# A change to a kernel

A Trainium2 kernel in raw Bass. Each change is traced through the code before it is run; then its result is given, and at the end why.

## The inputs

The reference program's inputs, by name, type and shape:

~~~text
x: float32 [6250, 256]
src: int32 [100000]
dst: int32 [100000]
edge_attr_64: float32 [100000, 64]
L0_gnn_W1: float32 [256, 576]
L0_gnn_b1: float32 [256]
L0_gnn_W2: float32 [256, 256]
L0_gnn_b2: float32 [256]
L0_gnn_W_ih: float32 [768, 256]
L0_gnn_b_ih: float32 [768]
L0_gnn_W_hh: float32 [768, 256]
L0_gnn_b_hh: float32 [768]
L1_gnn_W_u: float32 [8, 256]
L1_gnn_b_u: float32 [8]
L1_gnn_W_v: float32 [8, 256]
~~~

## The kernel

This version passes the check below. Parts that the changes do not touch are left out, as marked.

~~~python
import concourse.bass as bass
from concourse import mybir
from contextlib import ExitStack
F32 = mybir.dt.float32
I32 = mybir.dt.int32
BF16 = mybir.dt.bfloat16
ALU = mybir.AluOpType
ACT = mybir.ActivationFunctionType
AX = mybir.AxisListType
P = 128
N, E, H, ED, NH = 6250, 100000, 256, 64, 8
NB = -(-N // P)
NP = NB * P
PAD = NP - 1
HALF = 8
GROUP = 2 * HALF
NG = -(-E // (P * GROUP))
NT = NG * GROUP
NTX = NT + 2 * GROUP
HC = H // P
CH = 7
CQ = NT // CH
UNR = 7
NI = NB // UNR
NTAB = 2
SROWS = NP + 5 * P
SPIECE = SROWS // P // (NI - 1) * (H + 1)
UW = H + 1
XW = H + NH
XT = 880
XG = XT // GROUP
XC = 8
XQ = XT // XC
BT = NB + 1
EPS = 1e-5
SLOPE = 0.2
LOW = -1e30
NSPLIT = 3
WIN = 2
PACK = 4
# ... lines 41 to 46 stand in the diff
assert NB == NG
assert XT >= NT + 2 * NB - 2 and XT % GROUP == 0 and XT == XC * XQ and XQ <= P and GROUP % (PAIR * PACK) == 0
assert NB % UNR == 0 and NT % CH == 0
def flat(ap):
    return ap.rearrange("p o n -> p (o n)")
def nth(i, j):
    return i * UNR + (j + 1)
def pipeline(engine, stages):
    def one_pass(i, first):
        for j in range(UNR):
            for behind, stage in stages:
                if j >= behind:
                    stage(i, j - behind)
                elif not first:
                    stage(i - 1, UNR + j - behind)
    one_pass(0, True)
    with engine.Fori(1, NI) as i:
        one_pass(i, False)
    for j in range(UNR, UNR + max(behind for behind, _ in stages)):
        for behind, stage in stages:
            if 0 <= j - behind < UNR:
                stage(NI - 1, j - behind)
class Mem:
    def __init__(self, nc, stack, prefix=""):
        self.nc, self.stack, self.prefix, self.sems = nc, stack, prefix, []
    def sb(self, name, shape, dt=F32):
        return self.stack.enter_context(self.nc.sbuf_tensor(self.prefix + name, shape, dt))
    def ps(self, name, shape, dt=F32):
        return self.stack.enter_context(self.nc.psum_tensor(self.prefix + name, shape, dt))
    def sem(self, name):
        self.sems.append(self.stack.enter_context(self.nc.semaphore(self.prefix + name)))
        return self.sems[-1]
    def clear_sems(self):
        with self.nc.Block() as block:
            @block.gpsimd
            def _(pool):
# ... lines 83 to 86 left out
    def link(self, instruction):
        self.n += 1
        instruction.then_inc(self.sem, 1)
        self.engine.wait_ge(self.sem, self.base + self.n)
# ... lines 91 to 94 left out
def running_sums(nc, chain, a, b, width):
    d = 1
    while d < width:
        chain.link(nc.vector.tensor_copy(b[:, 0:d], a[:, 0:d]))
        chain.link(nc.vector.tensor_tensor(b[:, d:width], a[:, d:width], a[:, 0:width - d], ALU.add))
        a, b, d = b, a, 2 * d
    return a
def split_float(nc, chain, source, rest, parts):
    chain.link(nc.vector.tensor_copy(parts[0], source))
    chain.link(nc.vector.tensor_tensor(rest, source, parts[0], ALU.subtract))
    chain.link(nc.vector.tensor_copy(parts[1], rest))
    chain.link(nc.vector.tensor_tensor(parts[2], rest, parts[1], ALU.subtract))
def unpack(nc, word):
    return [nc.s_assert_within((word // 64 ** n) % 64, 0, NB - 1,
                               skip_runtime_bounds_check_because="a rank is below the number of nodes") for n in range(PACK)]
# ... lines 110 to 115 left out
def setup_phase(nc, K, D, A):
# ... lines 117 to 121 left out
    with ExitStack() as st:
# ... lines 123 to 152 left out
        ones = m.sb("ones", [P, P])
# ... lines 154 to 158 left out
        before = m.sb("before", [CQ, CH])
# ... lines 160 to 179 left out
        sums = [m.sb(f"sums{i}", [P, NB]) for i in range(2)]
# ... lines 181 to 197 left out
        crossed = [m.sb(f"crossed{i}", [P, NB]) for i in range(2)]
# ... lines 199 to 208 left out
        odd = m.sb("odd", [P, NB])
# ... lines 210 to 226 left out
        w1_in, weights_in, bias_in = m.sem("w1_in"), m.sem("weights_in"), m.sem("bias_in")
        consts, masks, floats, rows_out = m.sem("consts"), m.sem("masks"), m.sem("floats"), m.sem("rows_out")
        dst_out = m.sem("dst_out")
        turned, kept, dve_step = m.sem("turned"), m.sem("kept"), m.sem("dve_step")
        x_in = [m.sem(f"x_in{j}") for j in range(UNR)]
        x_turned, xT_ready, ab_done = m.sem("x_turned"), m.sem("xT_ready"), m.sem("ab_done")
        a_ready, b_ready, parts_ready = m.sem("a_ready"), m.sem("b_ready"), m.sem("parts_ready")
# ... lines 234 to 243 left out
        first_jobs, jobs = [], []
        for o in range(HC):
# ... lines 246 to 249 left out
            jobs.append((w1c2[:, o, :], K["W1cT"][:, cols]))
        for o in range(3 * HC):
            for k in range(HC):
                jobs.append((whh[:, o, k * P:(k + 1) * P], K["WhhT"][:, k, o * P:(o + 1) * P]))
                jobs.append((wih[:, o, k * P:(k + 1) * P], wihT[:, k, o * P:(o + 1) * P]))
        jobs += [(wuv[:, k * P:(k + 1) * P], K["WuvT"][:, k, :]) for k in range(HC)]
        FJ, JOBS = len(first_jobs), len(first_jobs) + len(jobs)
# ... lines 257 to 265 left out
        def _(sp):
# ... lines 267 to 273 left out
                sp.dma_start(rawi[name][0:tail, CH - 1, :],
                             e[whole:whole + tail * P].rearrange("(q p) -> q p", p=P)).then_inc(sem, 16)
                sp.dma_start(rawi[name][tail:tail + 1, CH - 1, 0:rest],
                             e[whole + tail * P:E].rearrange("(q p) -> q p", q=1)).then_inc(sem, 16)
            sp.wait_ge(consts, 1)
            load_edges("dst", dst_in)
            sp.wait_ge(consts, 2)
            e = A["dst"]
            sp.dma_start(previ[0:1, 0, 1:P], e[0:P - 1].rearrange("(q p) -> q p", q=1)).then_inc(prev_in, 16)
            sp.dma_start(previ[1:CQ, 0, :], e[P - 1:CQ * P - 1].rearrange("(q p) -> q p", p=P)).then_inc(prev_in, 16)
            sp.dma_start(previ[:, 1:CH - 1, :],
                         e[CQ * P - 1:whole - 1].rearrange("(c q p) -> q c p", q=CQ, p=P)).then_inc(prev_in, 16)
            sp.dma_start(previ[0:tail, CH - 1, :],
                         e[whole - 1:whole + tail * P - 1].rearrange("(q p) -> q p", p=P)).then_inc(prev_in, 16)
            sp.dma_start(previ[tail:tail + 1, CH - 1, 0:rest + 1],
                         e[whole + tail * P - 1:E].rearrange("(q p) -> q p", q=1)).then_inc(prev_in, 16)
            sp.wait_ge(consts, 3)
            load_edges("src", src_in)
            sp.dma_start(w1[:, :, :], A["W1"].rearrange("(o p) k -> p o k", p=P)).then_inc(w1_in, 16)
            for b in range(UNR):
                sp.dma_start(xs[:, b, :], A["x"][b * P:(b + 1) * P, :]).then_inc(x_in[b], 16)
            def table_part(n, source):
                sp.dma_start(D["EX"][:, n * P:(n + 1) * P].rearrange("(c q) p -> q c p", q=CQ), source).then_inc(x_table_out, 16)
            sp.wait_ge(marked, 1)
            table_part(0, prev[:, :, :])
            table_part(1, rawf["src"][:, :, :])
            table_part(2, rawf["dst"][:, :, :])
            def load_x(b):
                count = min(P, N - b * P)
                sp.wait_ge(x_turned, b - UNR + 1)
                sp.dma_start(xs[0:count, b % UNR, :], A["x"][b * P:b * P + count, :]).then_inc(x_in[b % UNR], 16)
            def store_a(b):
                sp.wait_ge(a_ready, b + 1)
                sp.dma_start(D["A"][b * P:(b + 1) * P, :], a_rows[:, b % UNR, :]).then_inc(a_out[b % UNR], 16)
            for b in range(NB + 3):
                if b + UNR < NB:
# ... lines 310 to 323 stand in the diff
            sp.wait_ge(x_keys_ready, 1)
            sp.dma_start(D["lo_rows"].rearrange("(c q) p -> q c p", q=XQ), xlo[:, :, :]).then_inc(x_out, 16)
            sp.dma_start(D["flag_rows"].rearrange("(c q) p -> q c p", q=XQ), xrows[:, :, 0:P]).then_inc(x_out, 16)
            sp.wait_ge(x_keys_ready, 2)
            sp.dma_start(D["keys"].rearrange("k (c q) -> (k c) q", q=XQ), xkeysT[:, :]).then_inc(x_out, 16)
            sp.wait_ge(x_out, 48)
            for j in range(UNR):
                sp.wait_ge(a_out[j], 16 * NI)
        @blk.gpsimd
        def _(pool):
            for mat in (K["ident"], next_node, next_block):
                nc.gpsimd.memset(mat[:, :], 0.0).then_inc(masks, 1)
            for mat in (K["before"], upto, under):
                nc.gpsimd.memset(mat[:, :], 1.0).then_inc(masks, 1)
            nc.gpsimd.iota(node_i[:, :], pattern=[[P, NB]], base=0, channel_multiplier=1).then_inc(masks, 1)
            nc.gpsimd.iota(column_i[:, :], pattern=[[1, P]], base=0, channel_multiplier=0).then_inc(masks, 1)
            nc.gpsimd.iota(xnum_i[:, :], pattern=[[XQ, XC]], base=0, channel_multiplier=1).then_inc(masks, 1)
            pool.wait_ge(masks, 9)
            for mat, op, fill, base, step, sign in ((K["ident"], ALU.not_equal, 1.0, 0, -1, 1), (K["before"], ALU.is_gt, 0.0, 0, -1, 1),
                                                    (upto, ALU.is_ge, 0.0, 0, 1, -1), (under, ALU.is_gt, 0.0, 0, 1, -1),
                                                    (next_node, ALU.not_equal, 1.0, 1, -1, 1),
                                                    (next_block, ALU.not_equal, 1.0, 1 - P, -P, 1)):
                nc.gpsimd.affine_select(out=mat[:, :], in_=mat[:, :], compare_op=op, fill=fill, base=base,
                                        pattern=[[step, P]], channel_multiplier=sign).then_inc(masks, 1)
            pool.wait_ge(tiles_ready, 1)
            pool.wait_ge(dst_out, 32)
            pool.indirect_dma_start(first_rows[:, :], None, D["dst_rows"],
                                    bass.IndirectOffsetOnAxis(ap=first_tile_i[:, 0:1], axis=0)).then_inc(first_in, 16)
            for b in range(NB):
                if b % UNR == 0 and b >= KEPT * UNR:
                    pool.wait_ge(rows_done, b // UNR - KEPT + 1)
                pool.indirect_dma_start(rows[:, b % (KEPT * UNR), :], None, D["dst_rows"],
                                        bass.IndirectOffsetOnAxis(ap=tile_i[:, b:b + 1], axis=0)).then_inc(rows_in[b // UNR], 16)
            pool.wait_ge(x_mapped, 1)
            pool.wait_ge(x_table_out, 48)
            for c in range(XC):
# ... lines 360 to 373 left out
        def _(act):
# ... lines 375 to 381 left out
            act.dma_start(D["B"][NP:NP + P, :], zeros[:, 0:NSPLIT * H // 2].bitcast(BF16)).then_inc(rows_out, 16)
            act.dma_start(K["bgate"][:, 0:3 * H], A["b_ih"].partition_broadcast(P)).then_inc(bias_in, 16)
            act.dma_start(bhh[:, :], A["b_hh"][0:2 * H].partition_broadcast(P)).then_inc(bias_in, 16)
            act.dma_start(K["bgate"][:, 3 * H:4 * H], A["b_hh"][2 * H:3 * H].partition_broadcast(P)).then_inc(bias_in, 16)
            act.dma_start(K["bu"][:, :], A["b_u"].partition_broadcast(P)).then_inc(bias_in, 16)
            with nc.allow_non_contiguous_dma(reason="256 words over the partitions"):
                act.dma_start(b2col[:, :], A["b2"].rearrange("(o p) -> p o", p=P)).then_inc(bias_in, 16)
            def clear_sums(t, piece):
                v = D[f"S{t}"].rearrange("n w -> (n w)").rearrange("(p r w) -> p r w", p=P, w=SPIECE)
                act.dma_start(v[:, piece, :].rearrange("p (k w) -> p k w", w=ZW),
                              zeros[:, :].unsqueeze(1).to_broadcast([P, SPIECE // ZW, ZW])).then_inc(tables_clear, 16)
            def keep_job(n, target):
                act.wait_ge(turned, n + 1)
                rows_n, cols_n = target.shape
                nc.scalar.copy(target, psJ[n % 2][0:rows_n, 0:cols_n]).then_inc(kept, 1)
            def keep_xT(b):
                act.wait_ge(x_turned, b + 1)
                nc.scalar.copy(xT[:, b % FEW, :], psX[b % 2][:, 0:H]).then_inc(xT_ready, 1)
            def keep(b):
                act.wait_ge(b_ready, b + 1)
                if b >= UNR:
                    act.wait_ge(a_out[b % UNR], 16 * (b // UNR))
                nc.scalar.copy(a_rows[:, b % UNR, :], psA[b % 4][:, 0:H]).then_inc(a_ready, 1)
                if b >= RING:
                    act.wait_ge(b_out[b % RING], 16 * (b // RING))
                nc.scalar.copy(parts[:, b % RING, 0:H], b_rows[:, b % FEW, :]).then_inc(hi_ready, 1)
            def keep_mid(b):
                act.wait_ge(rest_ready, b + 1)
                nc.scalar.copy(parts[:, b % RING, H:2 * H], b_rest[:, b % FEW, :]).then_inc(mid_ready, 1)
            for n, (_, target) in enumerate(first_jobs):
                keep_job(n, target)
            pieces = NTAB * PIECES
            for b in range(NB + 4):
                if b < NB:
                    keep_xT(b)
                if 2 <= b < NB + 2:
# ... lines 418 to 423 stand in the diff
                if b == 5:
                    act.wait_ge(ask, 6)
                    act.dma_start(D["loc_rows"][0:NT, :].rearrange("(c q) p -> q c p", q=CQ), loc16[:, :, :]).then_inc(loc_out, 16)
                    act.dma_start(D["loc_rows"][NT:NTX, :], locpad[:, :]).then_inc(loc_out, 16)
                if b == 8:
                    act.wait_ge(ask, 7)
                    act.dma_start(D["blocks"].rearrange("(c n) o -> c (n o)", c=CH), word_i[:, :]).then_inc(words_out, 16)
# ... lines 431 to 438 stand in the diff
            act.wait_ge(rows_out, 48)
            act.wait_ge(loc_out, 32)
            act.wait_ge(words_in, 16)
        @blk.tensor
        def _(pe):
            def turn(source, target):
                nrows, ncols = source.shape
                return nc.tensor.transpose(target[0:ncols, 0:nrows], source, K["ident"][0:nrows, 0:nrows])
            def turn_job(n, source):
                if n >= 2:
                    pe.wait_ge(kept, n - 1)
                turn(source, psJ[n % 2]).then_inc(turned, 1)
            def turn_x(b):
                if b >= 2:
                    pe.wait_ge(xT_ready, b - 1)
                pe.wait_ge(x_in[b % UNR], 16 * (b // UNR + 1))
                for k in range(HC):
                    t = nc.tensor.transpose(psX[b % 2][:, k * P:(k + 1) * P], xs[:, b % UNR, k * P:(k + 1) * P], K["ident"][:, :])
                t.then_inc(x_turned, 1)
            def project(b):
                pe.wait_ge(xT_ready, b + 1)
                if b >= 4:
                    pe.wait_ge(a_ready, b - 3)
                for k in range(HC):
                    t = nc.tensor.matmul(psA[b % 4][:, :], xT[:, b % FEW, k * P:(k + 1) * P], W1abT[:, k, :],
                                         start=(k == 0), stop=(k == HC - 1))
                t.then_inc(ab_done, 1)
            pe.wait_ge(masks, 15)
            pe.wait_ge(ask, 1)
            for c in range(CH):
                nc.tensor.matmul(psR[:, 0:NB], hotp[:, c, :], hotb[:, c, :], start=(c == 0), stop=(c == CH - 1))
            for c in range(CH):
                t = nc.tensor.matmul(psK[0:BT, 0:1], less[:, c, :], ones[0:CQ, 0:1], start=(c == 0), stop=(c == CH - 1))
            t.then_inc(answer, 1)
            pe.wait_ge(ask, 2)
            nc.tensor.matmul(psR[:, 0:NB], upto[:, :], hist[:, :], start=True, stop=False)
            nc.tensor.matmul(psR[:, 0:NB], ones[:, :], sums[1][:, :], start=False, stop=True).then_inc(answer, 1)
            pe.wait_ge(ask, 3)
            for c in range(4):
                turn(fresh[:, c, :], psR[:, c * CQ:(c + 1) * CQ])
            for c in range(4, CH):
                t = turn(fresh[:, c, :], psK[:, (c - 4) * CQ:(c - 3) * CQ])
            t.then_inc(answer, 1)
            pe.wait_ge(w1_in, 16)
            for n, (source, _) in enumerate(first_jobs):
                turn_job(n, source)
            pe.wait_ge(kept, FJ)
            for b in range(NB + 1):
                if b < NB:
                    turn_x(b)
                if b >= 1:
                    project(b - 1)
                if b == 1:
                    pe.wait_ge(ask, 4)
                    for c in range(CH):
                        bank, at = (psR, c) if c < 4 else (psK, c - 4)
                        t = nc.tensor.matmul(bank[0:CQ, at * P:(at + 1) * P], freshT[:, c * CQ:(c + 1) * CQ], upto[:, :], start=True, stop=True)
                    t.then_inc(answer, 1)
                if b == 3:
                    pe.wait_ge(ask, 5)
                    nc.tensor.matmul(psR[0:CQ, 0:CH], under[0:CQ, 0:CQ], total[:, :], start=True, stop=False)
                    nc.tensor.matmul(psR[0:CQ, 0:CH], ones[0:CQ, 0:CQ], before[:, :], start=False, stop=True).then_inc(answer, 1)
                if b == 5:
                    pe.wait_ge(ask, 6)
                    turn(block[:, :], psK[:, 3 * CQ:4 * CQ]).then_inc(answer, 1)
                if b == 7:
                    pe.wait_ge(ask, 7)
                    for c in range(4):
                        turn(rawf["src"][:, c, :], psR[:, c * CQ:(c + 1) * CQ])
                    for c in range(4, CH):
                        t = turn(rawf["src"][:, c, :], psK[:, (c - 4) * CQ:(c - 3) * CQ])
                    t.then_inc(answer, 1)
                if b == 9:
# ... lines 512 to 517 stand in the diff
                    nc.tensor.matmul(psK[:, 1:NB], next_block[:, :], edges_to[:, 0:NB - 1], start=True, stop=True).then_inc(answer, 1)
                if b == SHIFT_AT + 1:
                    pe.wait_ge(ask, 10)
                    nc.tensor.matmul(psR[:, 0:NB], upto[:, :], any_in[:, :], start=True, stop=False)
                    nc.tensor.matmul(psR[:, 0:NB], ones[:, :], sums[1][:, :], start=False, stop=True)
                    nc.tensor.matmul(psK[:, 0:1], ones[:, :], sums[0][:, NB - 1:NB], start=True, stop=True).then_inc(answer, 1)
                if b == SHIFT_AT + 4:
                    pe.wait_ge(ask, 11)
                    for c in range(XC):
                        t = turn(xrows[:, c, P:2 * P], (psR if c < 4 else psK)[:, c % 4 * XQ:(c % 4 + 1) * XQ])
                    t.then_inc(answer, 1)
                if b == SHIFT_AT + 7:
                    pe.wait_ge(ask, 12)
                    for c in range(XC):
                        t = turn(xrows[:, c, 2 * P:3 * P], (psR if c < 4 else psK)[:, c % 4 * XQ:(c % 4 + 1) * XQ])
                    t.then_inc(answer, 1)
# ... lines 534 to 545 stand in the diff
                for k in range(HC):
                    t = nc.tensor.matmul(psJ[(JOBS + n) % 2][:, 0:HALF3], stationary[k], wihT[:, k, cols], start=(k == 0), stop=(k == HC - 1))
                t.then_inc(turned, 1)
        @blk.vector
        def _(dve):
            c = Chain(dve, dve_step)
            link = c.link
            def add_bias(b):
                if b >= FEW:
                    dve.wait_ge(rest_ready, b - FEW + 1)
                dve.wait_ge(ab_done, b + 1)
                nc.vector.tensor_tensor(b_rows[:, b % FEW, :], psA[b % 4][:, H:2 * H], bias1[:, :], ALU.add).then_inc(b_ready, 1)
            def leave_rest(b):
                if b >= FEW:
                    dve.wait_ge(parts_ready, b - FEW + 1)
                dve.wait_ge(hi_ready, b + 1)
                nc.vector.tensor_tensor(b_rest[:, b % FEW, :], b_rows[:, b % FEW, :], parts[:, b % RING, 0:H], ALU.subtract).then_inc(rest_ready, 1)
            def leave_low(b):
                dve.wait_ge(mid_ready, b + 1)
                nc.vector.tensor_tensor(parts[:, b % RING, 2 * H:3 * H], b_rest[:, b % FEW, :], parts[:, b % RING, H:2 * H],
                                        ALU.subtract).then_inc(parts_ready, 1)
            def passes(first, last):
                for b in range(first, last + 1):
                    if 1 <= b < NB + 1:
                        add_bias(b - 1)
                    if 3 <= b < NB + 3:
                        leave_rest(b - 3)
                    if b >= 5:
                        leave_low(b - 5)
            nc.vector.memset(rawi["dst"][:, :, :], PAD).then_inc(consts, 1)
            link(nc.vector.memset(previ[:, :, :], PAD))
            nc.vector.memset(previ[0:1, 0, 0:1], -1).then_inc(consts, 1)
            nc.vector.memset(rawi["src"][:, :, :], PAD).then_inc(consts, 1)
            nc.vector.memset(minus[:, :], -1.0)
            nc.vector.memset(padrow[:, :], float(PAD))
            nc.vector.memset(locpad[:, :], 0.0)
            nc.vector.memset(ones[:, :], 1.0)
            nc.vector.memset(K["eps"][:, :], EPS)
            nc.vector.memset(K["neghalf"][:, :], -0.5)
            nc.vector.memset(K["srcT"][:, NT:NTX], float(PAD))
            nc.vector.memset(K["blocks"][:, :], 0)
            nc.vector.memset(zeros[:, :], 0.0)
            dve.wait_ge(masks, 9)
            nc.vector.tensor_copy(xnum[:, :], xnum_i[:, :])
            nc.vector.tensor_copy(node[:, :], node_i[:, :])
            link(nc.vector.tensor_copy(column[:, :], column_i[:, :]))
            nc.vector.tensor_scalar(K["winid"][:, 0:1], node[:, 0:1], 0.0, None, ALU.add)
            nc.vector.tensor_scalar(K["winid"][:, 1:2], node[:, 0:1], float(P), None, ALU.add)
            nc.vector.tensor_scalar(K["spare"][:, :], node[:, 0:1], float(NP), None, ALU.add)
            nc.vector.tensor_scalar(limit[:, :], node[:, 0:1], float(P), None, ALU.mult)
            dve.wait_ge(dst_in, 48)
            nc.vector.tensor_copy(rawf["dst"][:, :, :], rawi["dst"][:, :, :]).then_inc(floats, 1)
            nc.vector.tensor_scalar(hi_i[:, :], rawi["dst"][:, :, 0], 7, None, ALU.arith_shift_right)
            link(nc.vector.tensor_scalar(lo_i[:, :], rawi["dst"][:, :, 0], P - 1, None, ALU.bitwise_and))
            nc.vector.tensor_copy(hi[:, :], hi_i[:, :])
            link(nc.vector.tensor_copy(lo[:, :], lo_i[:, :]))
            nc.vector.tensor_tensor(less[:, :, :], column[0:CQ, 0:BT].unsqueeze(1).to_broadcast([CQ, CH, BT]),
                                    hi[:, :].unsqueeze(2).to_broadcast([CQ, CH, BT]), ALU.is_gt)
            nc.vector.tensor_tensor(hotp[:, :, :], column[0:CQ, :].unsqueeze(1).to_broadcast([CQ, CH, P]),
                                    lo[:, :].unsqueeze(2).to_broadcast([CQ, CH, P]), ALU.is_equal)
            nc.vector.tensor_tensor(hotb[:, :, :], column[0:CQ, 0:NB].unsqueeze(1).to_broadcast([CQ, CH, NB]),
                                    hi[:, :].unsqueeze(2).to_broadcast([CQ, CH, NB]), ALU.is_equal).then_inc(ask, 1)
            dve.wait_ge(src_in, 48)
            nc.vector.tensor_copy(rawf["src"][:, :, :], rawi["src"][:, :, :]).then_inc(floats, 1)
            dve.wait_ge(prev_in, 80)
            link(nc.vector.tensor_copy(prev[:, :, :], previ[:, :, :]))
            dve.wait_ge(answer, 1)
# ... lines 613 to 621 stand in the diff
            link(nc.vector.tensor_tensor(fresh[:, :, :], rawf["dst"][:, :, :], prev[:, :, :], ALU.not_equal))
            dve.wait_ge(answer, 2)
            link(nc.vector.tensor_scalar(tile[:, :], psR[:, 0:NB], -1.0, 0.0, ALU.add, ALU.max))
            link(nc.vector.tensor_scalar(tile_i[:, :], tile[:, :], 1.0, None, ALU.add))
            dve.sem_inc(tiles_ready, 1)
            nc.vector.tensor_scalar(prev[:, :, :], fresh[:, :, :], LOW, None, ALU.mult).then_inc(marked, 1)
            dve.sem_inc(ask, 1)
            dve.wait_ge(answer, 3)
            nc.vector.tensor_copy(freshT[:, 0:4 * CQ], psR[:, 0:4 * CQ])
            nc.vector.tensor_copy(freshT[:, 4 * CQ:NT], psK[:, 0:3 * CQ]).then_inc(ask, 1)
            dve.wait_ge(bias_in, 96)
            nc.vector.tensor_copy(b2cols[:, :, :], b2col[:, :].unsqueeze(2).to_broadcast([P, HC, P])).then_inc(b2_ready, 1)
            nc.vector.tensor_tensor(K["bgate"][:, 0:2 * H], K["bgate"][:, 0:2 * H], bhh[:, :], ALU.add)
            passes(0, 1)
            dve.wait_ge(answer, 4)
            nc.vector.tensor_copy(count[:, 0:4, :], psR[0:CQ, :].rearrange("q (c p) -> q c p", p=P))
            link(nc.vector.tensor_copy(count[:, 4:CH, :], psK[0:CQ, 0:3 * P].rearrange("q (c p) -> q c p", p=P)))
            link(nc.vector.tensor_copy(total[:, :], count[:, :, P - 1]))
            link(nc.vector.tensor_copy(run[0][:, :], total[:, :]))
            run_to = running_sums(nc, c, run[0], run[1], CH)
            nc.vector.tensor_tensor(before[:, :], run_to[:, :], total[:, :], ALU.subtract).then_inc(ask, 1)
            passes(2, 3)
            dve.wait_ge(answer, 5)
            link(nc.vector.tensor_copy(total[:, :], psR[0:CQ, 0:CH]))
            link(nc.vector.tensor_tensor(rank0[:, :], total[:, :], fresh[:, :, 0], ALU.add))
            link(nc.vector.tensor_scalar(rank0_i[:, :], rank0[:, :], -1.0, None, ALU.add))
            link(nc.vector.tensor_scalar(hi_i[:, :], rank0_i[:, :], 7, None, ALU.arith_shift_right))
            link(nc.vector.tensor_scalar(block[:, :], hi_i[:, :], float(NB - 1), None, ALU.min))
            link(nc.vector.tensor_scalar(shift[:, :], block[:, :], -float(P), -1.0, ALU.mult, ALU.add))
            link(nc.vector.tensor_tensor(shift[:, :], shift[:, :], total[:, :], ALU.add))
            link(nc.vector.tensor_tensor(count[:, :, :], count[:, :, :], shift[:, :].unsqueeze(2).to_broadcast([CQ, CH, P]), ALU.add))
            nc.vector.tensor_copy(loc16[:, :, :], count[:, :, :]).then_inc(ask, 1)
            passes(4, 5)
            dve.wait_ge(answer, 6)
            link(nc.vector.tensor_copy(blockT[:, :, :], psK[0:CH, 3 * CQ:4 * CQ].rearrange("c (n k) -> c n k", k=PACK)))
            link(nc.vector.tensor_copy(word[:, :], blockT[:, :, PACK - 1]))
            for k in reversed(range(PACK - 1)):
                link(nc.vector.scalar_tensor_tensor(word[:, :], word[:, :], 64.0, blockT[:, :, k], ALU.mult, ALU.add))
            nc.vector.tensor_copy(word_i[:, :], word[:, :]).then_inc(ask, 1)
            passes(6, 7)
            dve.wait_ge(answer, 7)
            nc.vector.tensor_copy(K["srcT"][:, 0:4 * CQ], psR[:, 0:4 * CQ])
            link(nc.vector.tensor_copy(K["srcT"][:, 4 * CQ:NT], psK[:, 0:3 * CQ]))
            dve.wait_ge(first_in, 16)
            link(nc.vector.tensor_scalar(first_rows[:, :], first_rows[:, :], limit[0:BT, 0:1], None, ALU.is_lt))
            link(nc.vector.tensor_reduce(part_of[:, :], first_rows[:, :], AX.X, ALU.add))
            nc.vector.tensor_scalar(spread[:, 0, :], K["ident"][0:BT, 0:BT], first_tile[:, 0:1], None, ALU.mult)
            nc.vector.tensor_scalar(spread[:, 1, :], K["ident"][0:BT, 0:BT], part_of[:, 0:1], None, ALU.mult).then_inc(ask, 1)
            passes(8, 9)
            dve.wait_ge(answer, 8)
            link(nc.vector.tensor_scalar(whole[:, :], psR[:, BT:2 * BT], float(P), None, ALU.is_equal))
            nc.vector.tensor_tensor(begin_tile[:, :], psR[:, 0:BT], whole[:, :], ALU.add)
            link(nc.vector.scalar_tensor_tensor(begin_lane[:, :], whole[:, :], -float(P), psR[:, BT:2 * BT], ALU.mult, ALU.add))
            nc.vector.tensor_tensor(tiles_of[:, :], begin_tile[:, 1:BT], begin_tile[:, 0:NB], ALU.subtract)
            link(nc.vector.tensor_tensor(holds[:, :], begin_lane[:, 1:BT], begin_lane[:, 0:NB], ALU.subtract))
            link(nc.vector.scalar_tensor_tensor(holds[:, :], tiles_of[:, :], float(P), holds[:, :], ALU.mult, ALU.add))
            nc.vector.tensor_scalar(holds[:, :], holds[:, :], 0.0, None, ALU.is_gt)
            link(nc.vector.tensor_scalar(whole[:, 0:NB], begin_lane[:, 1:BT], 0.0, None, ALU.is_gt))
            link(nc.vector.tensor_tensor(tiles_of[:, :], tiles_of[:, :], whole[:, 0:NB], ALU.add))
            link(nc.vector.tensor_tensor(tiles_of[:, :], tiles_of[:, :], holds[:, :], ALU.mult))
            passes(10, 10)
            link(nc.vector.tensor_copy(odd_i[:, :], tiles_of[:, :]))
# ... lines 684 to 693 stand in the diff
            nc.vector.tensor_tensor(limits[:, :], offset[:, :], tiles_of[:, :], ALU.add)
            link(nc.vector.tensor_reduce(xblock[:, :], xhot[:, :, :], AX.X, ALU.add))
            link(nc.vector.tensor_tensor(offset[:, :], begin_tile[:, 0:NB], offset[:, :], ALU.subtract))
            def count_rows(k):
                at, held = slice(k * UNR, (k + 1) * UNR), slice(k % KEPT * UNR, (k % KEPT + 1) * UNR)
                dve.wait_ge(rows_in[k], 16 * UNR)
                link(nc.vector.tensor_tensor(rows[:, held, :], rows[:, held, :], node[:, at].unsqueeze(2).to_broadcast([P, UNR, P]), ALU.is_le))
                link(nc.vector.tensor_reduce(within[:, at], rows[:, held, :], AX.X, ALU.add))
                dve.sem_inc(rows_done, 1)
            def choose(values, target):
                link(nc.vector.tensor_tensor(xhot[:, :, :], column[0:XQ, 0:NB].unsqueeze(1).to_broadcast([XQ, XC, NB]),
                                             xblock[:, :].unsqueeze(2).to_broadcast([XQ, XC, NB]), ALU.is_equal))
                link(nc.vector.tensor_tensor(xhot[:, :, :], xhot[:, :, :], values[0:XQ, :].unsqueeze(1).to_broadcast([XQ, XC, NB]), ALU.mult))
                link(nc.vector.tensor_reduce(target[:, :], xhot[:, :, :], AX.X, ALU.add))
            choose(limits, xlimit)
            passes(12, 12)
            count_rows(0)
            choose(offset, xtile)
            link(nc.vector.scalar_tensor_tensor(xlow[:, :], xlimit[:, :], -1.0, xnum[0:XQ, :], ALU.add, ALU.min))
            link(nc.vector.tensor_tensor(xtile[:, :], xtile[:, :], xlow[:, :], ALU.add))
            nc.vector.tensor_scalar(xtile_i[:, :], xtile[:, :], 0.0, None, ALU.max).then_inc(x_mapped, 1)
            passes(13, 13)
            count_rows(1)
            nc.vector.tensor_scalar(xkeys[:, 0, :], xblock[:, :], float(NB - 1), None, ALU.min)
            link(nc.vector.tensor_tensor(xreal[:, :], xnum[0:XQ, :], xlimit[:, :], ALU.is_lt))
            nc.vector.tensor_scalar(xlow[:, :], xblock[:, :], -float(NB), None, ALU.add)
            link(nc.vector.tensor_scalar(xlimit[:, :], xreal[:, :], -1.0, -LOW, ALU.add, ALU.mult))
            link(nc.vector.tensor_tensor(xlow[:, :], xlow[:, :], xreal[:, :], ALU.mult))
            link(nc.vector.tensor_scalar(xlow[:, :], xlow[:, :], float(P), float(NP), ALU.mult, ALU.add))
            for k in range(2, NB // UNR):
                count_rows(k)
                passes(12 + k, 12 + k)
            passes(12 + NB // UNR, SHIFT_AT - 1)
            link(nc.vector.tensor_scalar(begin[:, :], tile[:, :], float(P), None, ALU.mult))
            link(nc.vector.tensor_tensor(edges_to[:, :], begin[:, :], within[:, :], ALU.add))
            dve.sem_inc(ask, 1)
# ... lines 730 to 738 left out
            link(nc.vector.scalar_tensor_tensor(absent[:, :], psR[:, 0:NB], -1.0, node[:, :], ALU.mult, ALU.add))
            link(nc.vector.tensor_scalar(absent[:, :], absent[:, :], present[:, 0:1], None, ALU.add))
            link(nc.vector.scalar_tensor_tensor(place[:, :], psR[:, 0:NB], -1.0, absent[:, :], ALU.add, ALU.subtract))
            link(nc.vector.tensor_tensor(place[:, :], place[:, :], any_in[:, :], ALU.mult))
# ... lines 743 to 771 left out
def layer0_phase(nc, K, D, A):
    with ExitStack() as st:
# ... lines 774 to 819 left out
        ones = m.sem("ones")
# ... lines 821 to 828 left out
        def _(sp):
# ... lines 830 to 903 left out
        def _(pool):
# ... lines 905 to 939 left out
        def _(pe):
# ... lines 941 to 1000 left out
        def _(act):
# ... lines 1002 to 1004 left out
            act.wait_ge(ones, 1)
# ... lines 1006 to 1021 left out
        def _(dve):
# ... lines 1023 to 1025 left out
            def compare(chain, g, h, part):
# ... lines 1027 to 1036 left out
                if part == 2:
                    chain.link(nc.vector.tensor_tensor(earlier[:, :, :], same[h % 2][:, :, :],
                                                       K["before"][:, :].unsqueeze(1).to_broadcast([P, HALF, P]), ALU.mult))
                if part == 3:
                    chain.link(nc.vector.tensor_reduce(dup[:, :], earlier[:, :, :], AX.X, ALU.max))
                if part == 4:
                    chain.link(nc.vector.tensor_scalar(togo[:, :], ids, -1.0, K["spare"][:, 0:1], ALU.mult, ALU.add))
                    chain.link(nc.vector.tensor_tensor(togo[:, :], togo[:, :], dup[:, :], ALU.mult))
                    nc.vector.tensor_tensor(sink[h % 2][:, :], togo[:, :], ids, ALU.add).then_inc(sink_ready, 1)
            nc.vector.memset(hid[:, :, :], 1.0).then_inc(ones, 1)
# ... lines 1047 to 1052 left out
            with dve.Fori(0, NG) as g:
# ... lines 1054 to 1080 left out
                assert chain.n == PER
        phase.close()
        m.clear_sems()
def nodes_phase(nc, K, D, A):
    with ExitStack() as st:
        m = Mem(nc, st, "nd_")
        sums = m.sb("sums", [P, NTAB, UNR, UW])
# ... lines 1088 to 1120 left out
        def _(sp):
            def load(row, j, count=P):
                for t in range(NTAB):
                    sp.dma_start(sums[:, t, j, :], D[f"S{t}"][bass.ds(row, P), :]).then_inc(loaded[j], 16)
# ... lines 1125 to 1147 left out
        def _(pool):
# ... lines 1149 to 1152 left out
            def deviation(i, j):
# ... lines 1154 to 1157 left out
                nc.gpsimd.tensor_scalar(shift[:, j, :], moments[:, j, 0:1], -1.0, None, ALU.mult).then_inc(var_ready, 1)
                pool.wait_ge(var_ready, i * (3 * UNR) + (3 * j + 3))
                nc.gpsimd.tensor_tensor(shift[:, j, :], shift[:, j, :], rstd[:, j, :], ALU.mult).then_inc(rstd_ready, 1)
            pipeline(pool, [(3, deviation), (2, mix)])
        @block.tensor
        def _(pe):
            def turn_sums(i, j):
                pe.wait_ge(sumsT_ready, i * UNR + j)
                pe.wait_ge(loaded[j], i * (16 * (NTAB + 2)) + 16 * (NTAB + 2))
                for k in range(HC):
                    for t in range(NTAB):
                        last = nc.tensor.matmul(psT[:, k * P:(k + 1) * P], sums[:, t, j, k * P:(k + 1) * P], K["ident"][:, :],
                                                start=(t == 0), stop=(t == NTAB - 1))
                last.then_inc(sums_turned, 1)
            def gates(i, j):
                pe.wait_ge(gates_kept, i * UNR + max(j - 1, 0))
                pe.wait_ge(sumsT_ready, nth(i, j))
                for target, cols in ((psRZ[j % 2][:, :], slice(0, 2 * H)), (psN[j % 2][:, 0:H], slice(2 * H, 3 * H))):
                    for k in range(HC):
                        t = nc.tensor.matmul(target, sumsT[:, j, k * P:(k + 1) * P], K["WcT"][:, k, cols],
# ... lines 1178 to 1194 left out
        def _(act):
# ... lines 1196 to 1214 left out
        def _(dve):
            def start(i, j):
                dve.wait_ge(loaded[j], i * (16 * (NTAB + 2)) + 16 * (NTAB + 2))
                nc.vector.tensor_tensor(count[:, j:j + 1], sums[:, 0, j, H:UW], sums[:, 1, j, H:UW], ALU.add).then_inc(counted, 1)
                dve.wait_ge(counted, nth(i, j))
                nc.vector.scalar_tensor_tensor(addend[:, j, 0:2 * H], K["b2ih"][:, 0:2 * H], count[:, j:j + 1], hidden[:, j, 0:2 * H],
                                               ALU.mult, ALU.add)
                nc.vector.scalar_tensor_tensor(addend[:, j, 2 * H:3 * H], K["b2ih"][:, 2 * H:3 * H], count[:, j:j + 1],
                                               K["bgate"][:, 2 * H:3 * H], ALU.mult, ALU.add).then_inc(addend_ready, 1)
# ... lines 1224 to 1228 left out
            def candidate(i, j):
                dve.wait_ge(gates_open, nth(i, j))
                nc.vector.tensor_tensor(rz[:, j, 0:H], rz[:, j, 0:H], hidden[:, j, 2 * H:3 * H], ALU.mult).then_inc(reset_done, 1)
                dve.wait_ge(reset_done, nth(i, j))
                nc.vector.tensor_tensor(cand[:, j, :], cand[:, j, :], rz[:, j, 0:H], ALU.add).then_inc(cand_ready, 1)
            def update(i, j):
                dve.wait_ge(mixed, i * (2 * UNR) + 2 * (j + 1))
                nc.vector.tensor_tensor(tmp[:, j, :], tmp[:, j, :], rz[:, j, H:2 * H], ALU.mult).then_inc(held, 1)
# ... lines 1237 to 1248 left out
def layer1_phase(nc, K, D, A, O):
    with ExitStack() as st:
# ... lines 1251 to 1273 left out
        ones = m.sb("ones", [NH, P])
# ... lines 1275 to 1330 left out
        def _(sp):
# ... lines 1332 to 1355 left out
        def _(pool):
# ... lines 1357 to 1374 left out
        def _(pe):
# ... lines 1376 to 1395 left out
            def body(g, r, first, last):
# ... lines 1397 to 1401 left out
                nc.tensor.matmul(psE[:, SHRINK:SHRINK + NH], ones[:, :], drops[:, :], start=True, stop=True).then_inc(carries_turned, 1)
# ... lines 1403 to 1421 left out
        def _(act):
# ... lines 1423 to 1445 left out
        def _(dve):
# ... lines 1447 to 1455 left out
            def take_scores(g, r, c):
# ... lines 1457 to 1461 left out
                nc.vector.scalar_tensor_tensor(score[r][:, :, :], score[r][:, :, :], SLOPE, score[r][:, :, :],
                                               ALU.mult, ALU.max).then_inc(scores_ready, 1)
            def local_max(g, r, c):
# ... lines 1465 to 1469 left out
                nc.vector.tensor_tensor(ends[:, :, :], tile_of[:, :].unsqueeze(1).to_broadcast([P, 2, GROUP]),
                                        local[:, 0:P:P - 1].unsqueeze(2).to_broadcast([P, 2, GROUP]), ALU.mult).then_inc(ends_ready, 1)
# ... lines 1472 to 1488 left out
            for k in reversed(range(PACK - 1)):
                link(nc.vector.scalar_tensor_tensor(word[:, :], word[:, :], 64.0, xb[:, :, k, 0], ALU.mult, ALU.add))
# ... lines 1491 to 1494 left out
            nc.vector.memset(ones[:, :], 1.0)
# ... lines 1496 to 1508 left out
            nc.vector.tensor_scalar(stays[:, :], goes_on[:, :], -1.0, 1.0, ALU.mult, ALU.add)
# ... lines 1510 to 1514 left out
            def body(g, r, first, last):
# ... lines 1516 to 1534 left out
                nc.vector.tensor_scalar(drops[:, :], K["ident"][0:NH, 0:NH], drop[:, 0:1], None, ALU.mult).then_inc(carries_ready, 1)
# ... lines 1536 to 1539 left out
                c.link(nc.vector.tensor_tensor(picked[:, :, :], psM[:, CARRY:CARRY + 2 * GROUP].rearrange("p (n t) -> p n t", n=2),
                                               tile_of[:, :].unsqueeze(1).to_broadcast([P, 2, GROUP]), ALU.mult))
# ... lines 1542 to 1545 left out
                if not first:
                    dve.wait_ge(shrink_ready, g + 1)
                    c.link(nc.vector.tensor_scalar(factor[:, :], shrink[:, :], goes_on[:, bass.ds(g - 1, 1)], stays[:, bass.ds(g - 1, 1)],
                                                   ALU.mult, ALU.add))
# ... lines 1550 to 1553 left out
                if not first:
                    rows = acc[:, bass.ds(blocks[0], 1), :].rearrange("p o (n h) -> p (o n) h", h=NH)
                    dve.wait_ge(acc_done, g * PAIRS)
                    c.link(nc.vector.tensor_tensor(rows, rows, factor[:, :].unsqueeze(1).to_broadcast([P, XW // NH, NH]), ALU.mult))
                dve.wait_ge(weights_ready, g + 1)
                for q in range(4):
# ... lines 1560 to 1562 left out
                    nc.vector.tensor_tensor(f3, f3, w3, ALU.mult).then_inc(weighted, 1)
# ... lines 1564 to 1574 left out
                else:
                    assert c.n == steps["every"] or last
            groups(dve, body)
            dve.wait_ge(acc_done, XT // PAIR)
def output_phase(nc, K, D, A, O):
    with ExitStack() as st:
# ... lines 1581 to 1592 left out
        assert ends[-1] == NB
# ... lines 1594 to 1598 left out
        def _(sp):
# ... lines 1600 to 1609 left out
        def _(pool):
# ... lines 1611 to 1622 left out
        def _(act):
# ... lines 1624 to 1629 left out
        def _(dve):
# ... lines 1631 to 1634 left out
            def divide(u):
                f = acc[:, part(u), 0:H].rearrange("p b (n h) -> p b n h", h=NH)
                nc.vector.tensor_tensor(f, f, den[:, part(u), :].unsqueeze(2).to_broadcast([P, ends[u + 1] - ends[u], H // NH, NH]),
                                        ALU.mult).then_inc(divided, 1)
            def shifts(u):
                dve.wait_ge(rooted, u + 1)
                nc.vector.scalar_tensor_tensor(shift[:, part(u)], moments[:, part(u), 0], -1.0, rstd[:, part(u)],
                                               ALU.mult, ALU.mult).then_inc(shift_ready, 1)
# ... lines 1643 to 1681 left out
        K.update({"before": n.sb("before", [P, P]), "spare": n.sb("spare", [P, 1]),
                  "srcT": n.sb("srcT", [P, NTX]), "blocks": n.sb("blocks", [1, PACKED], I32),
                  "W1cT": n.sb("W1cT", [2 * ED, H]), "WcT": n.sb("WcT", [P, HC, 3 * H]), "b2ih": n.sb("b2ih", [P, 3 * H]),
                  "WhhT": n.sb("WhhT", [P, HC, 3 * H]), "WuvT": n.sb("WuvT", [P, HC, 2 * NH]),
                  "bgate": n.sb("bgate", [P, 4 * H]), "bu": n.sb("bu", [P, NH])})
# ... lines 1687 to 1721 left out
~~~

## The check

Each version is built for the chip and then run in the instruction-level simulator with its race detector on. The run must end, and the outputs must be finite and agree with the reference within bounds. A version can fail by a data race, a semaphore race, a deadlock, NaN or inf, wrong values, a read of memory that it has not written, or a refusal by the build. The simulator fills memory that was never written with NaN and refuses most reads of bytes that still belong to an earlier tile.

## Change 1, to the kernel above

~~~diff
--- before.py
+++ after.py
@@ -41,6 +41,7 @@
 PACKED = NTX // PACK
 PAIR = 2
 SHIFT_AT = 22
+JOBS_AT = 20
 XPACKED = XT // (PAIR * PACK)
 assert NB + 1 < 64 and NTX % PACK == 0
 assert SROWS // P % (NI - 1) == 0
@@ -310,14 +311,14 @@
                     load_x(b + UNR)
                 if b >= 3:
                     store_a(b - 3)
-                if b == 8:
+                if b == 4:
                     for n in range(2):
                         sp.dma_start(w1c2[:, :, n * ED:(n + 1) * ED],
                                      A["W1"][:, 2 * H:2 * H + ED].rearrange("(o p) k -> p o k", p=P)).then_inc(weights_in, 16)
                     sp.dma_start(whh[:, :, :], A["W_hh"].rearrange("(o p) k -> p o k", p=P)).then_inc(weights_in, 16)
-                if b == 12:
+                if b == 6:
                     sp.dma_start(wih[:, :, :], A["W_ih"].rearrange("(o p) k -> p o k", p=P)).then_inc(weights_in, 16)
-                if b == 16:
+                if b == 8:
                     sp.dma_start(w2[:, :, :], A["W2"].rearrange("(o p) k -> p o k", p=P)).then_inc(weights_in, 16)
                     sp.dma_start(wuv[0:NH, :], A["W_u"]).then_inc(weights_in, 16)
                     sp.dma_start(wuv[NH:2 * NH, :], A["W_v"]).then_inc(weights_in, 16)
@@ -418,6 +419,9 @@
                     keep(b - 2)
                 if b >= 4:
                     keep_mid(b - 4)
+                if b == JOBS_AT + 1:
+                    for n, (_, target) in enumerate(jobs):
+                        keep_job(FJ + n, target)
                 for n in range(pieces):
                     if b == 6 + n * 36 // pieces:
                         clear_sums(n // PIECES, n % PIECES)
@@ -431,8 +435,6 @@
                 if b == 14:
                     act.wait_ge(words_out, 16)
                     act.dma_start(K["blocks"][0:1, 0:NT // PACK], D["blocks"].rearrange("n o -> o n")).then_inc(words_in, 16)
-            for n, (_, target) in enumerate(jobs):
-                keep_job(FJ + n, target)
             for n, (_, _, target) in enumerate(products):
                 keep_job(JOBS + n, target)
             act.wait_ge(tables_clear, 16 * NTAB * PIECES)
@@ -512,6 +514,12 @@
                     pe.wait_ge(ask, 8)
                     nc.tensor.matmul(psR[:, 0:2 * BT], ones[0:BT, :], spread[:, :, :].rearrange("p n b -> p (n b)"),
                                      start=True, stop=True).then_inc(answer, 1)
+                if b == JOBS_AT:
+                    pe.wait_ge(weights_in, 112)
+                    pe.wait_ge(a_ready, b)
+                    for n, (source, _) in enumerate(jobs):
+                        turn_job(FJ + n, source)
+                    pe.wait_ge(kept, JOBS)
                 if b == SHIFT_AT:
                     pe.wait_ge(ask, 9)
                     nc.tensor.matmul(psR[:, 0:NB], next_node[:, :], edges_to[:, :], start=True, stop=True)
@@ -534,12 +542,8 @@
                 if b == SHIFT_AT + 10:
                     pe.wait_ge(ask, 13)
                     turn(xkeys[:, :, :].rearrange("q k c -> q (k c)"), psR).then_inc(answer, 1)
-            pe.wait_ge(weights_in, 112)
             pe.wait_ge(b2_ready, 1)
             pe.wait_ge(a_ready, NB)
-            for n, (source, _) in enumerate(jobs):
-                turn_job(FJ + n, source)
-            pe.wait_ge(kept, JOBS)
             for n, (stationary, cols, _) in enumerate(products):
                 if n >= 2:
                     pe.wait_ge(kept, JOBS + n - 1)
@@ -613,9 +617,7 @@
             link(nc.vector.tensor_scalar(first_tile[:, :], psK[0:BT, 0:1], -1.0, 0.0, ALU.add, ALU.max))
             nc.vector.tensor_scalar(first_tile_i[:, :], first_tile[:, :], 1.0, None, ALU.add)
             def prefix(values):
-                link(nc.vector.tensor_copy(sums[0][:, :], values))
-                total_to = running_sums(nc, c, sums[0], sums[1], NB)
-                assert total_to is sums[0]
+                link(nc.vector.tensor_tensor_scan(sums[0][:, :], ones[:, 0:NB], values, 0.0, ALU.mult, ALU.add))
                 nc.vector.tensor_tensor(sums[1][:, :], sums[0][:, :], values, ALU.subtract).then_inc(ask, 1)
             link(nc.vector.tensor_copy(hist[:, :], psR[:, 0:NB]))
             prefix(hist[:, :])
@@ -684,10 +686,9 @@
             link(nc.vector.tensor_scalar(odd_i[:, :], odd_i[:, :], 1, None, ALU.bitwise_and))
             link(nc.vector.tensor_copy(odd[:, :], odd_i[:, :]))
             link(nc.vector.tensor_tensor(odd[:, :], odd[:, :], tiles_of[:, :], ALU.add))
-            link(nc.vector.tensor_copy(crossed[0][:, :], odd[:, :]))
-            upto_block = running_sums(nc, c, crossed[0], crossed[1], NB)
+            upto_block, offset = crossed
+            link(nc.vector.tensor_tensor_scan(upto_block[:, :], ones[:, 0:NB], odd[:, :], 0.0, ALU.mult, ALU.add))
             passes(11, 11)
-            offset = crossed[1] if upto_block is crossed[0] else crossed[0]
             nc.vector.tensor_tensor(xhot[:, :, :], upto_block[0:XQ, :].unsqueeze(1).to_broadcast([XQ, XC, NB]),
                                     xnum[0:XQ, :].unsqueeze(2).to_broadcast([XQ, XC, NB]), ALU.is_le)
             link(nc.vector.tensor_tensor(offset[:, :], upto_block[:, :], odd[:, :], ALU.subtract))
~~~

### Trace

1. The hunks in order.
 - Constant `JOBS_AT = 20`.
 - SP: the weight loads move from b = 8, 12, 16 to b = 4, 6, 8 (w1c2, whh, wih, w2, wuv; semaphore `weights_in`).
 - ACT: the `keep_job(FJ + n, target)` loop moves from after the b loop into b == JOBS_AT + 1 = 21, after keep_xT, keep and keep_mid (psJ, `turned`, `kept`).
 - PE: the `turn_job(FJ + n, source)` loop moves into b == 20, with `weights_in` 112, `a_ready` b before it and `kept` JOBS after it.
 - PE tail: the old jobs and two of their waits go; `b2_ready` and `a_ready` NB remain.
 - DVE prefix: copy plus running_sums becomes one scan into sums[0].
 - DVE crossed: the same replacement; `upto_block, offset = crossed`.

2. SP loads. The increments are two for w1c2 (32), whh (48), wih (64), w2 (80), and two for wuv (112). The total matches `pe.wait_ge(weights_in, 112)`, and no intermediate value is waited on in the printed lines. At b = 4, SP passes `load_x(11)`, which needs x_turned >= 5, and `store_a(1)`, which needs a_ready >= 2. Neither depends on the jobs, so the loads go out well before PE reaches b = 20. The Trainium skill's DMA page says only the full count means that data has landed, and 112 is the full count of all seven DMAs. The allocations of the targets are among the left-out lines; the printed lines show no other use of those staging tiles in the loop.

3. Scan in prefix. Does it give the same sums? With op0 mult by ones and op1 add of the value, starting from 0.0, column j is the sum of values 0..j. The old version doubled d = 1, 2, 4, 8, 16, 32: six swaps, an even count, so the result was in sums[0], as its assert said. The new result is in sums[0] too, and sums[1] is still `sums[0] - values`. Shapes: ones[:, 0:49], values [P, 49], output [P, 49], all fp32 in SBUF. The tiles start at partition 0 as far as their full [P, ...] shapes show, so the different-quadrant hazard of the VectorE page does not arise.

4. Is `ones` written before the scan? `nc.vector.memset(ones[:, :], 1.0)` has no increment of its own, but `link(nc.vector.tensor_copy(column[:, :], column_i[:, :]))` follows on the same queue and is waited for, as are many later links. The skill describes VectorE's queue as strict FIFO, so the memset is well behind. `hist` is linked before `prefix(hist[:, :])`. The scan itself is linked before the subtract reads it. For the second prefix call, the old readers on PE are behind answer 2, which DVE has already waited for. This closes.

5. Scan in crossed. Old running_sums also returned crossed[0] after six swaps, hence offset was crossed[1]. The new unpacking names the same two tiles. `odd` is linked before the scan, the scan is linked before `xhot` and `offset` read it, and offset is fully written by the linked subtract. Fewer links only make the Chain's running number smaller; its instruction and its wait still use the same number. This closes.

6. PE jobs against ACT jobs. Entering b = 20, PE does `turn_x(20)` and `project(19)`, then reaches the new block:
 `pe.wait_ge(weights_in, 112)`
 `pe.wait_ge(a_ready, b)` with b = 20.
 Who makes a_ready 20? Only `keep` increments it, once a call: `nc.scalar.copy(a_rows[:, b % UNR, :], psA[b % 4][:, 0:H]).then_inc(a_ready, 1)`. So value 20 needs keep(0) through keep(19).

7. Where is keep(19) on ACT? The loop calls `keep(b - 2)`, so keep(19) is at ACT b = 21. At ACT b = 20 the call is keep(18), which leaves a_ready at 19. Can ACT reach keep(19)? Its b = 21 begins with `keep_xT(b)`, whose first line is `act.wait_ge(x_turned, b + 1)`, that is x_turned >= 22.

8. Who makes x_turned 22? `t.then_inc(x_turned, 1)` in turn_x, once per call. PE has called turn_x(0) to turn_x(20): 21 increments. The 22nd is turn_x(21), at the start of PE's b = 21, behind the block in which PE waits. First trips for comparison: after PE b = 0 the count is 1 and keep_xT(0) needs 1; after b = 1 it is 2 and keep_xT(1) needs 2. There is no spare increment, and first_jobs use `turned`, not `x_turned`.

9. Does the ordinary pipeline ever need so much? `project(b)` waits `a_ready, b - 3`: at PE b = 20, project(19) needs 16, supplied by keep(15) at ACT b = 17, whose keep_xT(17) needs x_turned 18. That has slack. The new wait asks for four more and crosses into ACT iteration 21.

10. Could anything else release it? DVE supplies b_ready for keep(19), through add_bias(19), but that is not the blocking wait. SP only consumes x_turned and a_ready. GpSimd's printed increments touch neither semaphore. So PE waits for a_ready 20, ACT waits for x_turned 22, and each is produced behind the other's wait in one instruction stream.

11. Even apart from that wait, a second loop exists. `turn_job(FJ + 2)` waits `kept` >= FJ + 1, and the keep_job calls sit at ACT b = 21 after the same keep_xT(21). PE can issue two jobs, no third, and `pe.wait_ge(kept, JOBS)` would also stay unmet. Both circles have the same cause: ACT's slot for the jobs is one keep_xT too late for PE's slot.

12. Remaining places. The tail waits, a_ready NB and the products with `kept` JOBS + n - 1, keep consistent numbering since the jobs are still numbered FJ.. before JOBS. They are never reached. Whether psJ shares banks with psA or psX is in left-out lines and does not affect the circle.

13. Weighing. The scans and the loads close. The circle of steps 7 and 8 depends on no timing: PE must stop at a_ready 20 with x_turned at 21, and ACT must stop at x_turned 22 with a_ready at 19. No printed line shows an earlier race or refusal. The forecast is a deadlock during setup, at pass 20 of the PE loop.

Verdict before the run: it deadlocks (chance of passing: 3 in 100).

### Result

The version deadlocked.

~~~text
DeadlockException: Deadlock detected!
simulate(): machine quiescent with 7 timeline(s) still parked — deadlock:
  Core 0: PE waits for ACT, ACT waits for PE.
  The program has branches, so an instruction said to be still to come may never run.
  Core 0: PE is stuck at I-1475 (EventSemaphore, just before kernel.py:448): su_a_ready (Sem155) is 19 and must be >= 20. ACT I-904 (TensorCopy, kernel.py:405) would add 1, but comes 2 instructions after I-901, where ACT is stuck; 29 more instructions would add to it.
  Core 0: ACT is stuck at I-901 (TensorCopy, kernel.py:400): su_x_turned (Sem152) is 21 and must be >= 22. PE I-1535 (Matmult, kernel.py:458) would add 1, but comes 31 instructions after I-1475, where PE is stuck; 27 more instructions would add to it.
  Core 0: SP is stuck at I-164 (DMACopy, kernel.py:305): su_x_turned (Sem152) is 21 and must be >= 22. PE I-1535 (Matmult, kernel.py:458) would add 1, but comes 31 instructions after I-1475, where PE is stuck; 27 more instructions would add to it.
  Core 0: PL is stuck at I-486 (EventSemaphore, just before kernel.py:366): su_ranked (Sem170) is 0 and must be >= 1. DVE I-2225 (TensorTensor, kernel.py:744) would add 1, but comes 27 instructions after I-2178, where DVE is stuck.
  Core 0: DVE is stuck at I-2178 (TensorTensor, kernel.py:561): su_ab_done (Sem154) is 20 and must be >= 21. PE I-1539 (Matmult, kernel.py:465) would add 1, but comes 34 instructions after I-1475, where PE is stuck; 28 more instructions would add to it.
~~~

## Trying a fix

Steps 6 to 8 found it: PE sits at su_a_ready 19 of 20 before turn_x(21), and ACT sits at su_x_turned 21 of 22 before keep(19). The job block must follow turn_x(21) and precede project(20), so that a_ready 20 still means a drained psA; xT_ready 22 covers psX.

~~~diff
--- before.py
+++ after.py
@@ -489,4 +489,11 @@
                 if b < NB:
                     turn_x(b)
+                if b == JOBS_AT + 1:
+                    pe.wait_ge(weights_in, 112)
+                    pe.wait_ge(xT_ready, b + 1)
+                    pe.wait_ge(a_ready, b - 1)
+                    for n, (source, _) in enumerate(jobs):
+                        turn_job(FJ + n, source)
+                    pe.wait_ge(kept, JOBS)
                 if b >= 1:
                     project(b - 1)
@@ -515,10 +522,4 @@
                     nc.tensor.matmul(psR[:, 0:2 * BT], ones[0:BT, :], spread[:, :, :].rearrange("p n b -> p (n b)"),
                                      start=True, stop=True).then_inc(answer, 1)
-                if b == JOBS_AT:
-                    pe.wait_ge(weights_in, 112)
-                    pe.wait_ge(a_ready, b)
-                    for n, (source, _) in enumerate(jobs):
-                        turn_job(FJ + n, source)
-                    pe.wait_ge(kept, JOBS)
                 if b == SHIFT_AT:
                     pe.wait_ge(ask, 9)
~~~

turn_x(21) now raises x_turned to 22, so ACT runs keep_xT(21), keep(19), keep_mid(17) and then the jobs. DVE stood in add_bias(20), so b_ready 20 and rest_ready 18 already exist. PE resumes project(20) after kept JOBS. Outstanding risks are a psJ overlap that is not printed, and a fault beyond the deadlock. The drained psA and psX make the first unlikely to matter. Chance of passing: 84 in 100.

The patched version passed the check.

The patch cures the deadlock, and the run shows both scans and the early loads in a version that passes (not run on a chip). "must follow turn_x(21) and precede project(20)" is too strong: ACT could instead run keep(19) and the jobs before keep_xT(21). The xT_ready wait guards a psX overlap guessed from left-out lines, and no run tested it alone. The jobs start one pass after `JOBS_AT`.

## Why change 1 failed

The rule comes from the code: a wait in an in-order stream cannot be met when the increment it needs stands behind the other engine's wait, and that wait needs an increment from behind the first. Before the change the jobs stood after both loops, where ACT had no keep_xT left ahead of them. The Trainium skill's debugging page names unsatisfiable semaphore waits as a cause of hangs, so a chip would hang too.

The trace in hindsight. The forecast was right, and steps 6 to 8 decided it. The last sentence of step 11 is false: it gives both circles one cause, ACT's late slot for the jobs. The `a_ready` circle comes from PE's own `pe.wait_ge(a_ready, b)`, which needs keep(19) of ACT's pass 21, and it would stay if only the jobs moved to ACT's pass 20. Step 11's second circle, through `kept`, is also real in the code: FJ and FJ + 1 can issue, FJ + 2 needs `kept` FJ + 1. The patched version lacks it, because turn_x(21) now stands before the jobs and lets ACT reach its slot. The passing run, with both scans in place, supports steps 3 to 5. Step 12 rightly left open the banks of psJ, which stand in left-out lines.

To carry over. When a block with waits moves into a software-pipelined loop, find for each wait the increment on the other engine that supplies it, and check that nothing in that engine's stream up to this increment needs, directly or through a third engine, an increment that the waiting engine issues only after the wait.
